# A change to a kernel

A Trainium2 kernel in raw Bass. Each change is traced through the code before it is run; then its result is given, and at the end why.

## The inputs

From the reference program:

~~~python
kernel_name = 'mk_prb_d2_jaxref_r8_e28b7a'
~~~

The reference program's inputs, by name, type and shape:

~~~text
L0_attn_tokens: float32 [4, 1024, 128]
L0_attn_wq: float32 [8, 128, 64]
L0_attn_wk: float32 [8, 128, 64]
L0_attn_wv: float32 [8, 128, 64]
L0_attn_wo: float32 [8, 64, 128]
L0_attn_w_lr: float32 [128, 2]
L0_attn_w_target: float32 [128, 128]
L0_attn_w_gates: float32 [128, 8]
L0_attn_rms_w: float32 [128]
L0_ffn_W_r: float32 [128, 128]
L0_ffn_W_k: float32 [128, 128]
L0_ffn_W_v: float32 [128, 128]
L0_ffn_mu_r: float32 [128]
L0_ffn_mu_k: float32 [128]
L1_attn_W_in: float32 [128, 384]
L1_attn_W_ctrl: float32 [128, 136]
L1_attn_b_ctrl: float32 [136]
L1_attn_w_q: float32 [128, 1, 4]
L1_attn_w_k: float32 [128, 1, 4]
L1_attn_w_v: float32 [128, 1, 4]
L1_attn_W_out: float32 [128, 128]
L1_attn_b_out: float32 [128]
L1_attn_ramp_logit: float32 [128]
L1_ffn_w1: float32 [512, 128]
L1_ffn_b1: float32 [512]
L1_ffn_w2: float32 [128, 512]
L1_ffn_b2: float32 [128]
~~~

## The kernel

This version passes the check below. Parts that the changes do not touch are left out, as marked.

~~~python
from contextlib import ExitStack
import concourse.bass as bass
from concourse import mybir
ALU = mybir.AluOpType
ACT = mybir.ActivationFunctionType
AX = mybir.AxisListType
F32 = mybir.dt.float32
BF16 = mybir.dt.bfloat16
ds = bass.ds
P = 128
EPS_LN = 1e-5
EPS_RMS = 1.1920928955078125e-07
MASKED = -1e30
Z_MIN = -44.0
def build(nc, A, out):
    B, N, D = A["L0_attn_tokens"].shape
    H, _, E = A["L0_attn_wq"].shape
    NT = N // P
    TILES = B * NT
    QUADS = TILES // 4
    PAIRS = H // 2
    STEPS = B * PAIRS
    UNITS = 2 * NT
# ... lines 24 to 30 left out
    FT = A["L1_ffn_w1"].shape[0] // P
    assert E1 == SUB == 32 and B == 4 and NB == 4
    x_dram = A["L0_attn_tokens"].rearrange("b (t p) d -> p (b t) d", p=P)
    out_dram = out.rearrange("b (t p) d -> p (b t) d", p=P)
    with ExitStack() as ctx:
        def sb(name, shape, dt=F32):
            return ctx.enter_context(nc.sbuf_tensor(name, shape, dt))
        sems = {}
        shared = {}
        for family, steps in {
            "conv": [f"conv{i}_{k}" for k in (2, 1, 0) for i in range(3)] + [f"conv{i}_done" for i in range(3)],
            "join": ["T2_raw", "T0_ready", "Z0_ready", "Tx0_ready"]
            + [f"{x}{k}_ready" for k in (1, 2, 3) for x in ("Z", "T", "Tx")] + ["Z4_ready", "Tx4_ready"],
            "state": ["St0_ready", "St1_ready", "St2_ready", "St3_ready"],
            "norm": ["sq_ready", "ss_raw", "ss_ready", "rn_a", "rn_b", "rn_ready"],
            "control": ["ctl_raw", "ctl_ready", "al_ready"],
            "read": ["rd_ready", "rsq_ready", "rss_raw", "rss_ready", "rrs_a", "rrs_b", "rrs_ready", "rdn_ready"],
            "qkv_done": [f"qkv{i}_done" for i in range(3)],
            "ffn_done": [f"ffn{t}_done" for t in range(FT)],
            "tok_turned": [f"tok{i}_turned" for i in range(3)],
            "join_products": [f"{x}{k}_done" for k in range(4) for x in ("Y", "ZY")],
            "AS_done": [f"AS{q}_done" for q in range(NB)],
            "qkv_ready": [f"qkv{i}_ready" for i in range(3)],
            "sigmoid": ["sg_e", "sg_l", "sg_ready"],
            "ce": [f"ce{i}_{x}" for x in ("e", "l", "s") for i in range(3)],
            "silu": [f"silu{i}_ready" for i in range(3)],
            "h_ready": [f"h{t}_ready" for t in range(FT)],
            "Bx_ready": [f"Bx{k}_ready" for k in range(4)],
# ... lines 59 to 64 stand in the diff
                shared[step] = (family, len(steps), i)
        def count(name, s):
            _, per, i = shared.get(name, (name, 1, 0))
            return s * per + (i + 1)
        def S(name):
            name = shared.get(name, (name,))[0]
            if name not in sems:
                sems[name] = ctx.enter_context(nc.semaphore(name))
            return sems[name]
        ps_all = ctx.enter_context(nc.psum_tensor("ps_all", [P, 8, 512], F32))
        def bank(i, n=1):
            return ps_all[:, i, :] if n == 1 else ps_all[:, i:i + n, :].rearrange("p b n -> p (b n)")
        X = sb("X", [P, TILES, D])
        stats = sb("stats", [P, TILES, 6])
        mean = sb("mean", [P, TILES])
        var = sb("var", [P, TILES])
        ve = sb("ve", [P, TILES])
        rstd = sb("rstd", [P, TILES])
        rms2 = sb("rms2", [P, TILES])
        rrms = sb("rrms", [P, TILES])
        ident = sb("ident", [P, P])
        identb = sb("identb", [P, P], BF16)
        causal = sb("causal", [P, P], BF16)
        w_in = sb("w_in", [P, 3 * D])
        w_ctrl = sb("w_ctrl", [P, CT])
        w_out = sb("w_out", [P, D])
        b_ctrl = sb("b_ctrl", [P, CT])
        b_out_sb = sb("b_out", [P, D])
# ... lines 93 to 95 left out
        conv_w = sb("conv_w", [P, 3, 4])
        w1T = sb("w1T", [P, FT * P])
        w2T = sb("w2T", [P, FT, D])
        masks = sb("masks", [P, 2 * P + NB + 8 * SUB])
        upto = masks[:, 0:P]
        beyond = masks[:, P:2 * P]
        in_block = masks[:, 2 * P:2 * P + NB]
        compact = masks[:, 2 * P + NB:].rearrange("p (k j) -> p k j", j=SUB)
        eye, below, upto_c = compact[:, 0, :], compact[:, 1, :], compact[:, 2, :]
        merge = compact[:, 3:8, :]
        persistent = sb
        l0 = ExitStack()
        def sb(name, shape, dt=F32):
            return l0.enter_context(nc.sbuf_tensor(name, shape, dt))
        wv_sb = sb("wv_sb", [P, H, E])
        wg_sb = sb("wg_sb", [P, H])
        rms_w = sb("rms_w", [P, 1])
        wqk = sb("wqk", [P, 2, 2 * E])
        wo_sb = sb("wo_sb", [P, PAIRS, D])
        w3 = sb("w3", [P, 3, D])
        w3T = sb("w3T", [P, 3, D])
        mu = sb("mu", [P, 4])
        TT = sb("TT", [P, B * N])
        V = sb("V", [P, TILES, H * E])
        G = sb("G", [P, TILES, H])
        Pbuf = sb("Pbuf", [P, 4, N])
        PT = sb("PT", [P, 2, N])
        Qp = sb("Qp", [P, 2, N])
# ... lines 124 to 129 stand in the diff
        rs = sb("rs", [P, UNITS])
        rinv = sb("rinv", [P, UNITS])
        gs = sb("gs", [P, 4, 2])
        xn = Pbuf[:, 0, 0:512].rearrange("p (t d) -> p t d", t=4)
        tn = Pbuf[:, 0, 512:1024].rearrange("p (t d) -> p t d", t=4)
        xT = sb("xT", [P, 2, 1 + 512])
        tS = sb("tS", [P, 2, 512])
        xr = Pbuf[:, 1, 512:1024]
        xk = Pbuf[:, 2, 0:512]
        tmr = Pbuf[:, 2, 512:1024]
        tmk = Pbuf[:, 3, 0:512]
        kr = Pbuf[:, 3, 512:1024]
        ka = PT[:, 0, 0:512]
        er = PT[:, 0, 512:1024]
        fo = PT[:, 1, 512:1024]
        eg = sb("eg", [P, 2, 32])
        w12 = sb("w12", [P, 2, 512])
        w12s = sb("w12s", [P, 2, 512])
        alpha = sb("alpha", [P, FT + 1])
        l0.close()
        sb = persistent
        xn1 = sb("xn1", [P, B, D])
        x1T = sb("x1T", [P, 512])
        qkv_in = sb("qkv_in", [P, 3, B, 3 + P])
        cy = sb("cy", [P, 3, B, P])
        ce = sb("ce", [P, 3, B, P])
        tok = sb("tok", [P, 3, B, D])
        sq = sb("sq", [P, 2, B, D])
# ... lines 158 to 211 left out
        def _(sp):
            for b in range(B):
                sp.dma_start(X[:, b * NT:(b + 1) * NT, :], x_dram[:, b * NT:(b + 1) * NT, :]).then_inc(S("x_loaded"), 16)
# ... lines 215 to 223 left out
                sp.dma_start(dst[:, :], A["L1_attn_" + name]).then_inc(S("l1_loaded"), 16)
            for name, dst in (("L1_attn_b_ctrl", b_ctrl), ("L1_attn_b_out", b_out_sb), ("L1_attn_ramp_logit", ramp),
                              ("L1_ffn_b2", b2row)):
                sp.dma_start(dst[:, :], A[name].partition_broadcast(P)).then_inc(S("l1_loaded"), 16)
            sp.dma_start(masks[:, :], A["masks"]).then_inc(S("l1_loaded"), 16)
            for t in range(FT):
                sp.dma_start(b1col[:, t:t + 1], A["L1_ffn_b1"][t * P:(t + 1) * P].rearrange("(p a) -> p a", a=1)).then_inc(S("l1_loaded"), 16)
            for i, name in enumerate(("w_q", "w_k", "w_v")):
                sp.dma_start(conv_w[:, i, :], A["L1_attn_" + name].rearrange("d a k -> d (a k)")).then_inc(S("l1_loaded"), 16)
            sp.dma_start(w12[:, 0, :].rearrange("p (t d) -> p t d", t=FT),
                         A["L1_ffn_w1"].rearrange("(t p) d -> p t d", p=P)).then_inc(S("w12_loaded"), 16)
            sp.dma_start(w12[:, 1, :], A["L1_ffn_w2"]).then_inc(S("w12_loaded"), 16)
            def load_qk(p):
                sp.dma_start(wqk[:, 0, :].rearrange("d (h e) -> d h e", h=2),
                             A["L0_attn_wq"][ds(p * 2, 2)].rearrange("h d e -> d h e")).then_inc(S("wqk_loaded"), 16)
                sp.dma_start(wqk[:, 1, :].rearrange("d (h e) -> d h e", h=2),
                             A["L0_attn_wk"][ds(p * 2, 2)].rearrange("h d e -> d h e")).then_inc(S("wqk_loaded"), 16)
            load_qk(0)
            with sp.Fori(0, STEPS) as n:
                nxt = sp.snap(((n + 1) % PAIRS))
                sp.wait_ge(S("proj_done"), n + 1)
                load_qk(nxt)
            sp.wait_ge(S("wqk_loaded"), 32 * (STEPS + 1))
            with sp.Fori(0, NT) as s:
                sp.wait_ge(S("res_ready"), s + 1)
                sp.dma_start(out_dram.rearrange("p (g t) d -> p g t d", g=B)[:, :, ds(s, 1), :].rearrange("p g a d -> p g (a d)"),
                             res[:, :, :]).then_inc(S("stored"), 16)
            sp.wait_ge(S("stored"), 16 * (NT + 1))
# ... lines 252 to 257 stand in the diff
            g.wait_ge(S("ident_zero"), 2)
            g.affine_select(out=ident[:, :], in_=ident[:, :], compare_op=ALU.not_equal, fill=1.0,
                            base=0, pattern=[[-1, P]], channel_multiplier=1).then_inc(S("ident_set"), 1)
            g.affine_select(out=causal[:, :], in_=causal[:, :], compare_op=ALU.is_ge, fill=MASKED,
                            base=0, pattern=[[-1, P]], channel_multiplier=1).then_inc(S("causal_set"), 1)
            g.wait_ge(S("ident_set"), 1)
            g.tensor_copy(identb[:, :], ident[:, :]).then_inc(S("causal_set"), 1)
            g.wait_ge(S("mu_loaded"), 32)
            for c in (0, 2):
                g.tensor_scalar(mu[:, c + 1:c + 2], mu[:, c:c + 1], -1.0, 1.0, ALU.mult, ALU.add).then_inc(S("mu_set"), 1)
            g.wait_ge(S("mu_set"), 2)
            def shift(i, qd):
                g.wait_ge(S("xT_ready"), i + 1)
                g.tensor_tensor(tmr, xT[:, qd, 0:512], mu[:, 1:2].to_broadcast([P, 512]), ALU.mult)
                g.tensor_tensor(tmk, xT[:, qd, 0:512], mu[:, 3:4].to_broadcast([P, 512]), ALU.mult).then_inc(S("shift_ready"), 1)
                g.wait_ge(S("tS_ready"), i + 1)
                g.tensor_copy(TT[:, ds(i * 512, 512)], tS[:, qd, :]).then_inc(S("TT_ready"), 1)
            def group(i, qd, ahead=True):
                g.wait_ge(S("kr_ready"), i + 1)
                g.tensor_tensor(ka, kr, kr, ALU.mult).then_inc(S("ka_ready"), 1)
                if ahead:
                    shift(i + 1, 1 - qd)
            shift(0, 0)
            with g.Fori(0, B - 1) as b:
                group(b * 2, 0)
                group(b * 2 + 1, 1)
            group(QUADS - 2, 0)
            group(QUADS - 1, 1, False)
            g.wait_ge(S("sign_ready"), 3)
            g.wait_ge(S("alpha_ready"), 2)
            for t in range(FT):
                g.tensor_tensor(w12s[:, 0, t * D:(t + 1) * D], w12s[:, 0, t * D:(t + 1) * D],
                                alpha[:, t:t + 1].to_broadcast([P, D]), ALU.mult)
            g.tensor_tensor(w12s[:, 1, :], w12s[:, 1, :], alpha[:, FT:FT + 1].to_broadcast([P, FT * P]),
                            ALU.mult).then_inc(S("bin_step"), 1)
            g.wait_ge(S("bin_step"), 1)
# ... lines 294 to 299 stand in the diff
            g.memset(ones[:, :], 1.0)
            g.memset(qkv_in[:, :, :, :], 0.0)
            g.memset(la_wide[:, :], 0.0).then_inc(S("l1_zero"), 1)
            g.memset(St[:, :, :, :], 0.0)
            g.memset(res[:, :, :], 0.0).then_inc(S("stored"), 16)
            g.memset(Bx[:, 0, :, :], 0.0)
            g.memset(Tx[:, :, :], 0.0)
            g.memset(Bx[:, 1, :, :], 0.0)
            g.memset(Px[:, :, :], 0.0)
            g.memset(Ax[:, :, :, :], 0.0)
            g.memset(gam_t[:, :, :], 0.0).then_inc(S("l1_zero"), 1)
            g.wait_ge(S("l1_zero"), 1)
            def tt(out, a, b, op, done=None):
                ins = g.tensor_tensor(out, a, b, op)
                if done:
                    ins.then_inc(S(done), 1)
            def over(ap, shape, at):
                return ap.unsqueeze(at).to_broadcast(shape)
            G3 = [P, GH, SUB]
            G4 = [P, B, H1, SUB]
            def front_gates(s, p):
                for i in range(3):
                    g.wait_ge(S(f"ce{i}_s"), count(f"ce{i}_s", s))
                    tt(cy[:, i, :, :], cy[:, i, :, :], ce[:, i, :, :], ALU.mult, f"silu{i}_ready")
                bt = sg[:, :, H1:2 * H1]
                tt(gam_b[:, :, :].rearrange("p (g h) j -> p g h j", g=B), over(bt, G4, 3),
                   below.unsqueeze(1).unsqueeze(1).to_broadcast(G4), ALU.mult, "bm_ready")
                tt(ogr[:, p, :, :], sg[:, :, 2 * H1:], over(ramp[:, :], [P, B, D], 1), ALU.mult, "ogr_ready")
                g.wait_ge(S("tok_ready"), count("tok_ready", s))
# ... lines 329 to 331 left out
                tt(laG[:, :, :], over(la.rearrange("p g h -> p (g h)"), G3, 2), over(below, G3, 1), ALU.mult, "laG_ready")
                tt(laX[:, :, :].rearrange("p g (h e) -> p g h e", h=H1), over(la, G4, 3),
                   ones[:, :].unsqueeze(1).unsqueeze(1).to_broadcast(G4), ALU.mult, "laX_ready")
            def front_decays(s, p):
                bt = sg[:, :, H1:2 * H1]
                g.wait_ge(S("gam_ready"), count("gam_ready", s))
                g.wait_ge(S("bm_ready"), count("bm_ready", s))
                tt(gam_m[:, :, :], gam[:, :, :], over(upto_c, G3, 1), ALU.mult, "gam_m_ready")
                tt(gam_b[:, :, :], gam_b[:, :, :], gam[:, :, :], ALU.mult, "gam_b_ready")
# ... lines 341 to 346 left out
                tt(Rv[:, p, :, SUB:], kn, over(bD[:, :], G3, 2), ALU.mult, "Rv_ready")
                tt(Qd[:, p, :, :], qn, over(dec[:, p, 0:16], G3, 2), ALU.mult, "Qd_ready")
# ... lines 349 to 358 left out
            with g.Fori(0, NT // 2 - 1) as i:
                front(i * 2 + 1, 1)
                front(i * 2 + 2, 0)
            front(NT - 1, 1)
        @block.scalar
        def _(act):
            act.wait_ge(S("w3_turned"), 1)
            act.activation(w3T[:, :, :], bank(0)[:, 0:384].rearrange("p (i d) -> p i d", i=3), ACT.Copy).then_inc(S("w3T_ready"), 1)
# ... lines 367 to 371 left out
            def first_root(y, x, t, nth):
                act.wait_ge(S("root_in"), nth)
                act.activation(t, x, ACT.Ln).then_inc(S("root_log"), 1)
                act.wait_ge(S("root_log"), nth)
# ... lines 376 to 379 left out
            def turned_x(i, qd):
                act.wait_ge(S("xn_turned"), i + 1)
                if qd == 1:
                    act.wait_ge(S("xT_ready"), i)
                    act.activation(xT[:, 1, 0:1], xT[:, 0, 512:513], ACT.Copy)
                act.activation(xT[:, qd, 1:513], bank(0), ACT.Copy).then_inc(S("xT_ready"), 1)
            def group(i, qd, ahead=True):
                def values(k):
                    act.wait_ge(S("v_done"), i * 4 + (k * 2 + 1))
                    act.activation(V[:, ds(i * 4 + k * 2, 1), :].rearrange("p a n -> p (a n)"),
                                   bank(6), ACT.Copy).then_inc(S("V_even"), 1)
                act.wait_ge(S("k_done"), i + 1)
                act.activation(kr, bank(2), ACT.Relu).then_inc(S("kr_ready"), 1)
                act.wait_ge(S("z_ready"), i * 2 + 1)
                act.activation(eg[:, qd, :], eg[:, qd, :], ACT.Exp, scale=-1.0).then_inc(S("z_exp"), 1)
                act.wait_ge(S("z_ready"), i * 2 + 2)
                act.activation(er, er, ACT.Exp, scale=-1.0).then_inc(S("z_exp"), 1)
                if ahead:
                    turned_x(i + 1, 1 - qd)
                values(0)
                act.wait_ge(S("z_exp"), i * 2 + 2)
                act.activation(eg[:, qd, :], eg[:, qd, :], ACT.Ln, bias=1.0).then_inc(S("z_log"), 1)
                act.activation(er, er, ACT.Ln, bias=1.0).then_inc(S("z_log"), 1)
                values(1)
                act.wait_ge(S("z_log"), i * 2 + 2)
                act.activation(er, er, ACT.Exp, scale=-1.0).then_inc(S("z_sigmoid"), 1)
                act.activation(eg[:, qd, :], eg[:, qd, :], ACT.Exp, scale=-1.0).then_inc(S("z_sigmoid"), 1)
            turned_x(0, 0)
            with act.Fori(0, B - 1) as b:
                group(b * 2, 0)
                group(b * 2 + 1, 1)
# ... lines 411 to 417 stand in the diff
            qk_evac(1)
            with act.Fori(0, STEPS) as n:
                for k in range(UNITS + 2):
                    if k < UNITS:
                        W = (k // 2 + 1) * P
                        if k >= 4:
                            act.wait_ge(S("PT_turned"), n * UNITS + (k - 3))
                        act.wait_ge(S("max_ready"), n * UNITS + (k + 1))
                        act.activation(Pbuf[:, k % 4, 0:W], bank(2 * (k % 2), 2)[:, 0:W], ACT.Exp,
                                       bias=nb[:, k:k + 1], accum_out=rs[:, k:k + 1]).then_inc(S("exp_done"), 1)
                    if k >= 2 and (k - 2) // 2 >= 4:
                        u = k - 2
                        W = (u // 2 + 1) * P
                        act.wait_ge(S("PT_turned"), n * UNITS + (u + 1))
                        act.wait_ge(S("pv_done"), n * UNITS + (u - 1))
                        act.activation(PT[:, u % 2, 512:W], bank(5)[:, 0:W - 512], ACT.Copy).then_inc(S("PT_hi"), 1)
                    if k in (10, UNITS + 1):
                        half = int(k != 10)
# ... lines 436 to 441 stand in the diff
            def cp(s, out, src, done, after=None, func=ACT.Copy, **kw):
                if after:
                    act.wait_ge(S(after), count(after, s))
                ins = act.activation(out, src, func, **kw)
                if done:
                    ins.then_inc(S(done), 1)
            def spread(s, dst, src, done, after):
                act.wait_ge(S(after), count(after, s))
                for q in range(NB):
                    r = slice(q * SUB, (q + 1) * SUB)
                    ins = act.activation(dst[r, :, q * SUB:(q + 1) * SUB], src[r, :, :], ACT.Copy)
                ins.then_inc(S(done), 1)
            def f_x1T(s):
                cp(s, x1T[:, :], bank(0), "x1T_ready", "xn1_turned")
                act.activation(qkv_in[:, :, :, 0:3].rearrange("p i g k -> p (i g) k"),
                               qkv_in[:, :, :, P:P + 3].rearrange("p i g k -> p (i g) k"), ACT.Copy).then_inc(S("halo_ready"), 1)
            def f_qkv(s):
                act.wait_ge(S("halo_ready"), count("halo_ready", s))
                for i in range(3):
                    act.wait_ge(S(f"qkv{i}_done"), count(f"qkv{i}_done", s))
                    act.activation(cy[:, i, :, :], bank(1 + i).rearrange("p (g t) -> p g t", g=B), ACT.Copy,
                                   scale=conv_w[:, i, 3:4])
                    act.activation(qkv_in[:, i, :, 3:], bank(1 + i).rearrange("p (g t) -> p g t", g=B),
                                   ACT.Copy).then_inc(S(f"qkv{i}_ready"), 1)
            def f_sigmoid_e(s):
                cp(s, sg[:, :, :], ctl[:, :, :], "sg_e", "ctl_ready", ACT.Exp, scale=-1.0)
                for i in range(3):
                    cp(s, ce[:, i, :, :], ce[:, i, :, :], f"ce{i}_e", f"conv{i}_done", ACT.Exp, scale=-1.0)
# ... lines 470 to 500 left out
            def b_maps(s):
                act.wait_ge(S("Ac_ready"), count("Ac_ready", s))
                for h in range(H1):
                    r = slice(h * E1, (h + 1) * E1)
                    ins = act.activation(Ax[r, :, :, h * E1:(h + 1) * E1].rearrange("p q g e -> p (q g) e"),
                                         Ac[r, :, :, :].rearrange("p q g e -> p (q g) e"), ACT.Copy)
# ... lines 507 to 551 left out
            with act.Fori(0, NT // 2 - 1) as i:
                round_of(i * 2, 0, True)
                round_of(i * 2 + 1, 1, True)
            round_of(NT - 2, 0, True)
            round_of(NT - 1, 1, False)
        @block.tensor
        def _(pe):
# ... lines 559 to 596 left out
                    if t >= 2:
                        pe.wait_ge(S("V_odd" if t % 2 else "V_even"), i * 2 + 1)
                    pe.matmul(bank(6 + t % 2), tS[:, qd, t * P:(t + 1) * P],
                              wv_sb[:, :, :].rearrange("p h e -> p (h e)"), start=True, stop=True).then_inc(S("v_done"), 1)
                pe.wait_ge(S("ka_ready"), i + 1)
                for t in range(4):
                    ins = pe.matmul(bank(4)[:, t * P:(t + 1) * P], ka[:, t * P:(t + 1) * P], w3T[:, 2, :],
                                    start=True, stop=True)
                ins.then_inc(S("v2_done"), 1)
                if ahead:
                    gates(i + 1, 1 - qd)
            turn(0)
            gates(0, 0)
            with pe.Fori(0, B - 1) as b:
                group(b * 2, 0)
                group(b * 2 + 1, 1)
            group(QUADS - 2, 0)
            group(QUADS - 1, 1, False)
            def project(i, c_first):
                b_next = i // PAIRS
                for c in range(2):
                    ins = pe.matmul(bank(2 * c_first + c), wqk[:, c_first, :],
                                    TT[:, ds(b_next * N + c * 512, 512)], start=True, stop=True)
                return ins
            pe.wait_ge(S("V_even"), TILES // 2)
            pe.wait_ge(S("V_odd"), TILES // 2)
            pe.wait_ge(S("TT_ready"), QUADS)
            pe.wait_ge(S("x_ffn"), QUADS)
# ... lines 625 to 634 stand in the diff
                for k in range(UNITS + 3):
                    if k < UNITS:
                        ib, hh = divmod(k, 2)
                        if k == 0:
                            pe.wait_ge(S("qk_act"), n + 1)
                            pe.wait_ge(S("qk_dve"), n + 1)
                        if k >= 2:
                            pe.wait_ge(S("exp_done"), n * UNITS + (k - 1))
                        for c in range(ib // 4 + 1):
                            w = min(512, (ib + 1) * P - c * 512)
                            last = c == ib // 4
                            ins = pe.matmul(bank(2 * (k % 2) + c)[:, 0:w], Qp[:, hh, ib * P:(ib + 1) * P],
                                            K[:, c * 512:c * 512 + w], start=True, stop=not last)
                        d0 = (ib % 4) * P
# ... lines 649 to 663 stand in the diff
                        pe.wait_ge(S("exp_done"), n * UNITS + (u + 1))
                        for j in range(u // 2 + 1):
# ... lines 666 to 671 stand in the diff
                        half = int(k != 10)
                        pe.wait_ge(S("Sx_ready"), n * 2 + (half + 1))
                        if half:
                            pe.wait_ge(S("OT_ready"), n * 2 + 1)
                        for t in range(4):
                            ins = pe.transpose(bank(7 - half)[:, t * P:(t + 1) * P],
                                               Sx[:, t, :, :].rearrange("p h e -> p (h e)"), ident[:, :])
                        ins.then_inc(S("R_turned"), 1)
                    if 3 <= k:
                        u = k - 3
                        ib, hh = divmod(u, 2)
# ... lines 683 to 688 stand in the diff
                        if u >= 8:
                            pe.wait_ge(S("PT_hi"), n * 8 + (u - 7))
                        for j in range(ib + 1):
                            ins = pe.matmul(bank(6 + ib // 4)[64 * hh:64 * hh + 64, (ib % 4) * P:(ib % 4 + 1) * P],
                                            Vp[:, j, 64 * hh:64 * hh + 64], PT[:, u % 2, j * P:(j + 1) * P],
                                            start=(j == 0), stop=(j == ib))
                        ins.then_inc(S("pv_done"), 1)
# ... lines 696 to 702 stand in the diff
            pe.wait_ge(S("bin_ready"), 1)
            pe.wait_ge(S("qk_act"), STEPS + 1)
            pe.wait_ge(S("qk_dve"), STEPS + 1)
            for i in range(2):
                for t in range(FT):
                    ins = pe.transpose(bank(i)[:, t * P:(t + 1) * P], w12[:, i, t * P:(t + 1) * P], ident[:, :])
            ins.then_inc(S("bin_done"), 1)
            pe.wait_ge(S("l1_loaded"), 16 * 15)
            pe.wait_ge(S("bin_turned"), 2)
            pe.wait_ge(S("l1_zero"), 1)
            def wait(s, *names):
                for name in names:
                    pe.wait_ge(S(name), count(name, s))
            def wait_small(s, *names):
                pe.wait_ge(S("l1_zero"), 1)
                wait(s, *names)
            def f_xn(s):
                wait(s, "xn1_ready")
                for g in range(B):
                    ins = pe.transpose(bank(0)[:, g * P:(g + 1) * P], xn1[:, g, :], ident[:, :])
                ins.then_inc(S("xn1_turned"), 1)
            def f_qkv(s):
                wait(s, "x1T_ready")
                for i in range(3):
                    pe.matmul(bank(1 + i), w_in[:, i * D:(i + 1) * D], x1T[:, :], start=True, stop=True).then_inc(S(f"qkv{i}_done"), 1)
            def f_control(s):
                wait(s, "qkv0_ready")
                for g in range(B):
# ... lines 731 to 738 left out
            def f_decay(s):
                wait(s, "laG_ready", "tok_ready")
# ... lines 741 to 743 left out
                wait(s, "laX_ready")
# ... lines 745 to 797 left out
            def b_w(s, p):
                wait(s, "Tx4_ready", "Rv_ready")
# ... lines 800 to 897 left out
            with pe.Fori(0, NT // 2 - 1) as i:
                round_of(i * 2, 0, True)
                round_of(i * 2 + 1, 1, True)
            round_of(NT - 2, 0, True)
            round_of(NT - 1, 1, False)
        @block.vector
        def _(v):
            def row_moments(name, raw="stats_raw"):
                even, odd = stats[:, :, 1], stats[:, :, 4]
                v.wait_ge(S(raw), B)
                v.tensor_tensor(mean[:, :], even, odd, ALU.add).then_inc(S(name), 1)
                v.tensor_tensor(ve[:, :], even, odd, ALU.subtract).then_inc(S(name), 1)
                v.tensor_tensor(rms2[:, :], stats[:, :, 2], stats[:, :, 5], ALU.add).then_inc(S(name), 1)
# ... lines 911 to 914 left out
                v.scalar_tensor_tensor(var[:, :], rms2[:, :], 1.0 / D, ve[:, :], ALU.mult, ALU.add).then_inc(S("stats_done"), 1)
            def tile_stats(q, name):
                for t in range(NT):
                    ins = v.bn_stats(stats[:, ds(q * NT + t, 1), :].rearrange("p a s -> p (a s)"),
                                     X[:, ds(q * NT + t, 1), :].rearrange("p a d -> p (a d)"))
                ins.then_inc(S(name), 1)
            def refine_root(y, x, t, nth):
                v.wait_ge(S("root_exp"), nth)
                v.tensor_tensor(t, y, y, ALU.mult).then_inc(S("root_step"), 1)
                v.wait_ge(S("root_step"), nth * 3 - 2)
                v.scalar_tensor_tensor(t, t, -0.5, x, ALU.mult, ALU.mult).then_inc(S("root_step"), 1)
                v.wait_ge(S("root_step"), nth * 3 - 1)
                v.scalar_tensor_tensor(y, t, 1.5, y, ALU.add, ALU.mult).then_inc(S("root_step"), 1)
                v.wait_ge(S("root_step"), nth * 3)
            v.wait_ge(S("x_loaded"), 16 * B)
            with v.Fori(0, B) as q:
# ... lines 931 to 933 left out
            v.tensor_scalar(ve[:, :], var[:, :], EPS_LN, None, ALU.add).then_inc(S("root_in"), 1)
# ... lines 935 to 939 left out
            v.tensor_scalar(ve[:, :], ve[:, :], EPS_RMS, None, ALU.add).then_inc(S("root_in"), 1)
# ... lines 941 to 943 left out
            def normalise(i):
                for t in range(4):
                    ins = v.tensor_scalar(xn[:, t, :], X[:, ds(i * 4 + t, 1), :].rearrange("p a d -> p (a d)"),
                                          mean[:, ds(i * 4 + t, 1)], rstd[:, ds(i * 4 + t, 1)],
# ... lines 948 to 950 left out
                for t in range(4):
                    ins = v.tensor_scalar(tn[:, t, :], xn[:, t, :], rrms[:, ds(i * 4 + t, 1)], None, ALU.mult)
# ... lines 953 to 956 left out
            def values(i, k):
                v.wait_ge(S("v_done"), i * 4 + (k * 2 + 2))
                v.tensor_copy(V[:, ds(i * 4 + (k * 2 + 1), 1), :].rearrange("p a n -> p (a n)"),
                              bank(7)).then_inc(S("V_odd"), 1)
            def mixed(i, qd):
                v.wait_ge(S("shift_ready"), i + 1)
                v.scalar_tensor_tensor(xr, xT[:, qd, 1:513], mu[:, 0:1], tmr, ALU.mult, ALU.add)
                v.scalar_tensor_tensor(xk, xT[:, qd, 1:513], mu[:, 2:3], tmk, ALU.mult, ALU.add).then_inc(S("xrk_ready"), 1)
            def group(i, qd, ahead=True):
# ... lines 966 to 981 left out
                v.tensor_tensor(X[:, ds(i * 4, 4), :], X[:, ds(i * 4, 4), :], fo.rearrange("p (t d) -> p t d", t=4),
                                ALU.add).then_inc(S("x_ffn"), 1)
                v.wait_ge(S("z_sigmoid"), i * 2 + 2)
                v.tensor_scalar(G[:, ds(i * 4, 4), :], eg[:, qd, :].rearrange("p (t h) -> p t h", t=4), 1.0, None,
# ... lines 986 to 989 left out
            with v.Fori(0, B - 1) as b:
                group(b * 2, 0)
                group(b * 2 + 1, 1)
            group(QUADS - 2, 0)
            group(QUADS - 1, 1, False)
            v.wait_ge(S("w12_loaded"), 32)
            v.tensor_reduce(alpha[:, 0:FT], w12[:, 0, :].rearrange("p (t d) -> p t d", t=FT), AX.X, ALU.add,
                            apply_absolute_value=True)
            v.tensor_reduce(alpha[:, FT:FT + 1], w12[:, 1, :], AX.X, ALU.add, apply_absolute_value=True).then_inc(S("alpha_sum"), 1)
# ... lines 999 to 1002 left out
            v.tensor_scalar(ramp[:, :], ramp[:, :], 1.0, None, ALU.add).then_inc(S("ramp_step"), 1)
            v.wait_ge(S("ramp_step"), 1)
            v.reciprocal(ramp[:, :], ramp[:, :]).then_inc(S("ramp_ready"), 1)
            def copy_v(i, pr):
                v.tensor_scalar(Vp[:, :, :], V[:, ds((i // PAIRS) * NT, NT), ds(pr * 2 * E, 2 * E)], 1.0, None,
# ... lines 1008 to 1010 left out
            v.tensor_scalar(Vp[:, :, :], V[:, 0:NT, 0:2 * E], 1.0, None, ALU.mult).then_inc(S("Vp_ready"), 1)
            v.wait_ge(S("proj_done"), 1)
            v.tensor_copy(K[:, :], bank(2, 2)).then_inc(S("qk_dve"), 1)
            v.wait_ge(S("x_ffn"), QUADS)
            v.memset(gs[:, 0, 0:1], 0.0).then_inc(S("x1_done"), 1)
            with v.Fori(0, B) as batch:
                tile0 = v.snap(batch * NT)
                with v.Fori(0, PAIRS) as pr:
                    n = v.snap(batch * PAIRS + pr)
                    nxt = v.snap((n + 1) % STEPS)
                    nxt_pair = v.snap((n + 1) % PAIRS)
                    for k in range(UNITS + 2):
                        if k < UNITS:
                            W = (k // 2 + 1) * P
                            v.wait_ge(S("scores_done"), n * UNITS + (k + 1))
                            v.tensor_reduce(nb[:, k:k + 1], bank(2 * (k % 2), 2)[:, 0:W], AX.X, ALU.max,
                                            negate=True).then_inc(S("max_ready"), 1)
                        if k >= 2:
                            u = k - 2
                            W = min(512, (u // 2 + 1) * P)
                            if u >= 2:
                                v.wait_ge(S("pv_done"), n * UNITS + (u - 1))
                            v.wait_ge(S("PT_turned"), n * UNITS + (u + 1))
                            v.tensor_copy(PT[:, u % 2, 0:W], bank(4)[:, 0:W]).then_inc(S("PT_lo"), 1)
                        if k in (9, UNITS + 1):
                            half = int(k != 9)
                            v.wait_ge(S("exp_done"), n * UNITS + (8 * half + 8))
                            v.reciprocal(rinv[:, 8 * half:8 * half + 8], rs[:, 8 * half:8 * half + 8]).then_inc(S("gs_step"), 1)
                            v.wait_ge(S("gs_step"), n * 4 + (2 * half + 1))
                            v.tensor_tensor(gs[:, :, :], rinv[:, 8 * half:8 * half + 8].rearrange("p (t h) -> p t h", h=2),
                                            G[:, ds(tile0 + 4 * half, 4), ds(pr * 2, 2)], ALU.mult).then_inc(S("gs_step"), 1)
                            v.wait_ge(S("gs_step"), n * 4 + (2 * half + 2))
                            v.tensor_copy(Sx[:, :, :, :], gs[:, :, :].unsqueeze(3).to_broadcast([P, 4, 2, E])).then_inc(S("Sx_ready"), 1)
                        if k == 12:
                            v.wait_ge(S("pv_done"), n * UNITS + 8)
                            v.wait_ge(S("R_ready"), n * 2 + 1)
                            v.tensor_tensor(OT[:, 0:512], bank(6), R[:, 0, :], ALU.mult).then_inc(S("OT_ready"), 1)
                    v.wait_ge(S("proj_done"), n + 2)
                    v.tensor_copy(K[:, :], bank(2, 2)).then_inc(S("qk_dve"), 1)
                    v.wait_ge(S("pv_done"), n * UNITS + UNITS)
# ... lines 1051 to 1059 stand in the diff
            row_moments("row_step2", "stats_raw2")
            v.wait_ge(S("stats_done"), 2)
            v.tensor_scalar(ve[:, :], var[:, :], EPS_LN, None, ALU.add).then_inc(S("root_in"), 1)
            refine_root(rstd[:, :], ve[:, :], rms2[:, :], 3)
            v.wait_ge(S("bin_done"), 1)
            v.tensor_copy(w1T[:, :], bank(0)).then_inc(S("bin_turned"), 1)
            v.tensor_copy(w2T[:, :, :].rearrange("p t d -> p (t d)"), bank(1)).then_inc(S("bin_turned"), 1)
            v.wait_ge(S("l1_zero"), 1)
            XS = X[:, :, :].rearrange("p (g t) d -> p g t d", g=B)
            MS = mean[:, :].rearrange("p (g t) -> p g t", g=B)
            RS = rstd[:, :].rearrange("p (g t) -> p g t", g=B)
            def wait(s, *names):
                for name in names:
                    v.wait_ge(S(name), count(name, s))
            def over(ap, shape, at):
                return ap.unsqueeze(at).to_broadcast(shape)
            def flat(t):
                return t.rearrange("p g j -> p (g j)")
            def by_head(t, h):
                return t.rearrange("p (g h) j -> p g h j", g=B)[:, :, h, :]
            G3 = [P, GH, SUB]
            def f_xn(s):
                for g in range(B):
                    ins = v.tensor_scalar(xn1[:, g, :], XS[:, g, ds(s, 1), :].rearrange("p a d -> p (a d)"),
                                          MS[:, g, ds(s, 1)], RS[:, g, ds(s, 1)], ALU.subtract, ALU.mult)
                ins.then_inc(S("xn1_ready"), 1)
            def f_control(s):
                wait(s, "ctrl_done")
                for i in range(2):
                    ins = v.tensor_tensor(ctl[:, 2 * i:2 * i + 2, :], bank(i)[:, 0:2 * CT].rearrange("p (g c) -> p g c", g=2),
                                          over(b_ctrl[:, :], [P, 2, CT], 1), ALU.add)
# ... lines 1091 to 1093 left out
            def f_alpha(s):
                wait(s, "sg_ready")
                v.tensor_scalar(al[:, :, :], sg[:, :, 0:H1], 0.98, 0.01, ALU.mult, ALU.add).then_inc(S("al_ready"), 1)
            def f_conv(s, k):
                for i in range(3):
                    wait(s, f"qkv{i}_ready" if k == 2 else f"conv{i}_{k + 1}")
                    v.scalar_tensor_tensor(cy[:, i, :, :], qkv_in[:, i, :, k:k + P], conv_w[:, i, k:k + 1],
                                           cy[:, i, :, :], ALU.mult, ALU.add).then_inc(S(f"conv{i}_{k}"), 1)
# ... lines 1102 to 1110 left out
            def f_residual(s, p):
                wait(s, "ffn_out")
                v.tensor_tensor(acc[:, p, :, :].unsqueeze(2), XS[:, :, ds(s, 1), :], bank(2).rearrange("p (g a d) -> p g a d", g=B, a=1),
                                ALU.add).then_inc(S("acc_ready"), 1)
                wait(s, "acc_ready")
                v.tensor_tensor(acc[:, p, :, :], acc[:, p, :, :], over(b2row[:, :], [P, B, D], 1), ALU.add).then_inc(S("acc2_ready"), 1)
            def refine(y, x, t, names, s, last):
# ... lines 1118 to 1122 left out
                v.scalar_tensor_tensor(y, t, 1.5, y, ALU.add, ALU.mult).then_inc(S(last), 1)
            def f_sums(s):
# ... lines 1125 to 1129 left out
                v.tensor_reduce(ss[:, :, :], sq[:, :, :, :].rearrange("p i g (h e) -> p i (g h) e", e=E1), AX.X, ALU.add).then_inc(S("ss_raw"), 1)
# ... lines 1131 to 1139 left out
            def f_gam_t(s):
                wait(s, "gam_m_ready")
                v.transpose(flat(gam_t[:, :, :]), flat(gam_m[:, :, :])).then_inc(S("gam_t_ready"), 1)
            def f_kk(s, p):
                wait(s, "kk_done", "gam_b_ready")
# ... lines 1145 to 1175 left out
            def b_pw(s, p):
                wait(s, "PW_done", "Qd_ready")
# ... lines 1178 to 1194 left out
            def b_state(s):
                wait(s, "St0_ready", "Bc_ready")
                for q in range(NB):
                    wait(s, f"AS{q}_done")
                    v.tensor_tensor(St[:, q + 1, :, :], bank(4)[:, 0:P].rearrange("p (g j) -> p g j", g=B),
                                    Bc[:, q, :, :], ALU.add).then_inc(S(f"St{q + 1}_ready"), 1)
            def b_read(s):
                wait(s, "MS_done", "Ov_ready")
                for h in range(H1):
                    ins = v.tensor_tensor(by_head(rd[:, :, :], h), bank(4 + h)[:, 0:P].rearrange("p (g j) -> p g j", g=B), by_head(Ov[:, :, :], h), ALU.add)
                ins.then_inc(S("rd_ready"), 1)
            def b_read_sums(s):
# ... lines 1207 to 1209 left out
                v.tensor_reduce(rss[:, :], rsq, AX.X, ALU.add).then_inc(S("rss_raw"), 1)
                wait(s, "rss_raw")
                v.tensor_scalar(rss[:, :], rss[:, :], 1.0 / E1, 1e-6, ALU.mult, ALU.add).then_inc(S("rss_ready"), 1)
# ... lines 1213 to 1217 left out
            def b_out(s, p):
                wait(s, "out_done")
                v.tensor_tensor(ao[:, :, :], bank(7).rearrange("p (g d) -> p g d", g=B), over(b_out_row, [P, B, D], 1),
                                ALU.add).then_inc(S("ao1"), 1)
                wait(s, "ao1", "ogr_ready")
# ... lines 1223 to 1225 left out
                v.tensor_tensor(res[:, :, :], acc[:, p, :, :], ao[:, :, :], ALU.add).then_inc(S("res_ready"), 1)
# ... lines 1227 to 1280 left out
            with v.Fori(0, NT // 2 - 1) as i:
                round_of(i * 2, 0, True)
                round_of(i * 2 + 1, 1, True)
            round_of(NT - 2, 0, True, False)
            round_of(NT - 1, 1, False, False)
# ... lines 1286 to 1321 left out
~~~

## The check

Each version is built for the chip and then run in the instruction-level simulator with its race detector on. The run must end, and the outputs must be finite and agree with the reference within bounds. A version can fail by a data race, a semaphore race, a deadlock, NaN or inf, wrong values, a read of memory that it has not written, or a refusal by the build. The simulator fills memory that was never written with NaN and refuses most reads of bytes that still belong to an earlier tile.

## Change 1, to the kernel above

~~~diff
--- before.py
+++ after.py
@@ -59,6 +59,10 @@
             "Y_ready": [f"Y{k}_ready" for k in range(4)],
             "Bm_ready": [f"Bm{k}_ready" for k in range(4)],
             "roots": ["rn_l", "rn_e"],
+            "log_decays_ready": ["laG_ready", "laX_ready"],
+            "gam_masked": ["gam_m_ready", "gam_b_ready"],
+            "decayed": ["Rv_ready", "Qd_ready"],
+            "betas_ready": ["bm_ready", "ogr_ready"],
             "read_roots": ["rrs_l", "rrs_e"],
         }.items():
             for i, step in enumerate(steps):
@@ -124,6 +128,7 @@
         K = sb("K", [P, N])
         Vp = sb("Vp", [P, NT, 2 * E])
         OT = sb("OT", [P, N])
+        share = sb("share", [P, N])
         R = sb("R", [P, 2, 512])
         Sx = sb("Sx", [P, 4, 2, E])
         nb = sb("nb", [P, UNITS])
@@ -252,6 +257,7 @@
         @block.gpsimd
         def _(g):
             g.memset(ident[:, :], 0.0).then_inc(S("ident_zero"), 1)
+            g.memset(share[:, :], 0.0).then_inc(S("share_ready"), 1)
             g.memset(causal[:, :], 0.0).then_inc(S("ident_zero"), 1)
             g.memset(Qp[:, :, :], 0.0).then_inc(S("q_zero"), 1)
             g.memset(xT[:, 0, 0:1], 0.0).then_inc(S("halo_zero"), 1)
@@ -294,6 +300,13 @@
             g.tensor_tensor(w12s[:, :, :], w12s[:, :, :], w12[:, :, :], ALU.subtract).then_inc(S("bin_step"), 1)
             g.wait_ge(S("bin_step"), 2)
             g.tensor_tensor(w12[:, :, :], w12[:, :, :], w12s[:, :, :], ALU.add).then_inc(S("bin_ready"), 1)
+            g.wait_ge(S("x_ffn"), QUADS)
+            with g.Fori(0, B) as batch:
+                with g.Fori(0, PAIRS) as pr:
+                    g.wait_ge(S("share_ready"), batch * PAIRS + (pr + 2))
+                    rows = X[:, ds(batch * NT, NT), :]
+                    g.tensor_tensor(rows, rows, share[:, :].rearrange("p (t d) -> p t d", t=NT),
+                                    ALU.add).then_inc(S("x1_done"), 1)
             g.wait_ge(S("x1_done"), 1 + STEPS)
             g.wait_ge(S("bin_turned"), 2)
             g.wait_ge(S("ramp_ready"), 1)
@@ -411,7 +424,7 @@
             group(QUADS - 2, 0)
             group(QUADS - 1, 1, False)
             def qk_evac(nth):
-                act.wait_ge(S("proj_done"), nth)
+                act.wait_ge(S("q_proj_done"), nth)
                 act.activation(Qp[0:64, 0, :], bank(0, 2)[0:64, :], ACT.Copy, scale=SCALE)
                 act.activation(Qp[64:128, 1, :], bank(0, 2)[64:128, :], ACT.Copy, scale=SCALE).then_inc(S("qk_act"), 1)
             act.wait_ge(S("q_zero"), 1)
@@ -436,6 +449,9 @@
                         act.wait_ge(S("R_turned"), n * 2 + (half + 1))
                         act.activation(R[:, half, :], bank(7 - half), ACT.Copy).then_inc(S("R_ready"), 1)
                 qk_evac(n + 2)
+                act.wait_ge(S("x1_done"), n + 1)
+                act.wait_ge(S("wo_done"), n + 1)
+                act.activation(share[:, :], bank(6, 2), ACT.Copy).then_inc(S("share_ready"), 1)
             first_root(rstd[:, :], ve[:, :], rms2[:, :], 3)
             act.wait_ge(S("x1_done"), 1 + STEPS)
             act.wait_ge(S("l1_zero"), 1)
@@ -625,10 +641,10 @@
             pe.wait_ge(S("causal_set"), 2)
             pe.wait_ge(S("wo_loaded"), 16)
             pe.wait_ge(S("wqk_loaded"), 32)
-            for c in (0, 1):
+            for c, done in ((0, "q_proj_done"), (1, "proj_done")):
                 for j in range(2):
                     ins = pe.matmul(bank(2 * c + j), wqk[:, c, :], TT[:, j * 512:(j + 1) * 512], start=True, stop=True)
-            ins.then_inc(S("proj_done"), 1)
+                ins.then_inc(S(done), 1)
             with pe.Fori(0, STEPS) as n:
                 nxt = pe.snap((n + 1) % STEPS)
                 pr = pe.snap(n % PAIRS)
@@ -649,15 +665,9 @@
                         ins = pe.matmul(bank(2 * (k % 2) + ib // 4)[:, d0:d0 + P], identb[:, :], causal[:, :],
                                         start=False, stop=True)
                         ins.then_inc(S("scores_done"), 1)
-                    if k == UNITS:
-                        pe.wait_ge(S("wqk_loaded"), n * 32 + 64)
-                        pe.wait_ge(S("exp_done"), n * UNITS + (UNITS - 1))
-                        project(nxt, 0)
                     if 2 <= k < UNITS + 2:
                         u = k - 2
-                        if u == 0:
-                            pe.wait_ge(S("x1_done"), n + 1)
-                        else:
+                        if u > 0:
                             pe.wait_ge(S("PT_lo"), n * UNITS + u)
                             if u - 1 >= 8:
                                 pe.wait_ge(S("PT_hi"), n * 8 + (u - 8))
@@ -666,6 +676,10 @@
                             ins = pe.transpose(bank(4 + j // 4)[:, (j % 4) * P:(j % 4 + 1) * P],
                                                Pbuf[:, u % 4, j * P:(j + 1) * P], ident[:, :])
                         ins.then_inc(S("PT_turned"), 1)
+                    if k == UNITS:
+                        pe.wait_ge(S("wqk_loaded"), n * 32 + 64)
+                        pe.wait_ge(S("exp_done"), n * UNITS + (UNITS - 1))
+                        project(nxt, 0).then_inc(S("q_proj_done"), 1)
                     if k == UNITS + 1:
                         project(nxt, 1).then_inc(S("proj_done"), 1)
                     if k in (10, UNITS + 1):
@@ -683,6 +697,7 @@
                         pe.wait_ge(S("causal_set"), 2)
                         if u == 0:
                             pe.wait_ge(S("Vp_ready"), n + 1)
+                            pe.wait_ge(S("share_ready"), n + 1)
                         if u == 8:
                             pe.wait_ge(S("R_ready"), n * 2 + 1)
                         pe.wait_ge(S("PT_lo"), n * UNITS + (u + 1))
@@ -696,7 +711,7 @@
                 for ib in range(NT):
                     if ib % 4 == 0:
                         pe.wait_ge(S("OT_ready"), n * 2 + (ib // 4 + 1))
-                    ins = pe.matmul(bank(4 + ib // 4)[:, (ib % 4) * P:(ib % 4 + 1) * P], OT[:, ib * P:(ib + 1) * P],
+                    ins = pe.matmul(bank(6 + ib // 4)[:, (ib % 4) * P:(ib % 4 + 1) * P], OT[:, ib * P:(ib + 1) * P],
                                     wo_sb[:, ds(pr, 1), :].rearrange("p a d -> p (a d)"), start=True, stop=True)
                 ins.then_inc(S("wo_done"), 1)
             pe.wait_ge(S("x1_done"), 1 + STEPS)
@@ -1051,9 +1066,6 @@
                     v.wait_ge(S("R_ready"), n * 2 + 2)
                     v.tensor_tensor(OT[:, 512:1024], bank(7), R[:, 1, :], ALU.mult).then_inc(S("OT_ready"), 1)
                     copy_v(nxt, nxt_pair)
-                    v.wait_ge(S("wo_done"), n + 1)
-                    v.tensor_tensor(X[:, ds(tile0, NT), :], X[:, ds(tile0, NT), :],
-                                    bank(4, 2).rearrange("p (t d) -> p t d", t=NT), ALU.add).then_inc(S("x1_done"), 1)
                 v.wait_ge(S("x1_done"), batch * PAIRS + (PAIRS + 1))
                 tile_stats(batch, "stats_raw2")
             v.wait_ge(S("x1_done"), 1 + STEPS)
~~~

### Trace

1. The diff, hunk by hunk.
   - Four new semaphore families: `log_decays_ready`, `gam_masked`, `decayed`, `betas_ready`.
   - New SBUF tensor `share` [P, N] among the l0 tensors.
   - GpSimd memset of `share`, incrementing `share_ready`.
   - GpSimd now adds `share` into `X` and increments `x1_done`.
   - `qk_evac` waits on `q_proj_done`.
   - ScalarE copies banks 6 and 7 into `share` at the end of each step.
   - The first projection increments two semaphores.
   - `project(nxt, 0)` moves after the transposes of `k == UNITS` and increments `q_proj_done`. The `x1_done` wait of u = 0 is removed.
   - PE waits on `share_ready` before the first PV matmul.
   - The output projection goes to `bank(6 + ib // 4)` instead of banks 4 and 5.
   - VectorE loses its add into `X`.

2. Shared families: can one increment stand in for another? `count` gives s*2+1 for the first name and s*2+2 for the second. In the printed GpSimd code, `bm_ready` precedes `ogr_ready`, `laG_ready` precedes `laX_ready`, `gam_m_ready` precedes `gam_b_ready`, and `Rv_ready` precedes `Qd_ready`. Each pair is incremented once per step by a single engine. At s = 0 the values are 1 and 2, at s = 1 they are 3 and 4, at the last step 2*NT-1 and 2*NT. The page on PSUM states that the GpSimd queue is strict FIFO. Printed waits go through `count`. Some waits on other names stand in lines left out.

3. `share` contents and order. The memset raises `share_ready` to 1. ScalarE's first copy must follow it. PE at n = 0, u = 0 executes `pe.wait_ge(S("share_ready"), n + 1)`, that is 1, before the PV matmuls. It later increments `wo_done` to 1, on which ScalarE waits. The chain memset, PE, ScalarE closes that write pair.

4. `share` and `X` over the steps. At n = 0 ScalarE waits for `x1_done` >= 1, which VectorE's memset of `gs` supplies, and raises `share_ready` to 2. GpSimd waits for batch*PAIRS + pr + 2 = 2, adds, and raises `x1_done` to 2. At n = 1 ScalarE needs `x1_done` >= 2, so the copy cannot overtake the add. At n = STEPS-1 the add raises `x1_done` to STEPS+1, the value of the later waits `1 + STEPS`. VectorE's `tile_stats(batch, ...)` waits for batch*PAIRS + PAIRS + 1, which is the last add of that batch. GpSimd reads SBUF only, and [P, NT, D] equals N columns because D = P in the views used. The operands are legal.

5. Aliasing after `l0.close()`: what did VectorE's old `x1_done` increment cover? It followed `copy_v`, which writes `Vp`, an l0 tensor. GpSimd's layer-1 memsets now wait on `x1_done` from GpSimd itself, but also on `g.wait_ge(S("bin_turned"), 2)`. VectorE increments `bin_turned` after the last `copy_v` in its FIFO. The last `Qp` write precedes the `share` copy on ScalarE. Those stale writes stay ordered.

6. Projection split. `project(nxt, 0)` writes banks 0 and 1 after `exp_done` >= n*UNITS + 15, so the k = 14 scores have been read. `qk_evac(n + 2)` waits for `q_proj_done` n+2: one increment before the loop and n+1 within it. ScalarE has run exp k = 15 before that, which needed `scores_done` 16, so the Qp readers are done. Banks 2 and 3 are rewritten at k = 17 after the u = 15 transposes waited for `exp_done` 16. The next scores wait for `qk_act` and `qk_dve`. This part holds.

7. Banks 6 and 7 across the step boundary. ScalarE reads both for `share`. PE's first write there in step n+1 is the PV matmul of u = 0 at k = 3, after `share_ready` >= n+2. That is ScalarE's copy of step n. The R transposes at k = 10 come later. Closed.

8. Banks 6 and 7 within the step: who reads bank 6 before the output projection overwrites it?
   - For `half` = 0, at k = 10, the turned R goes to bank 7. VectorE reads bank 6 at k = 12 for `OT[:, 0:512]` and raises `OT_ready` to n*2+1.
   - For `half` = 1, at k = UNITS+1 = 17, PE waits for `OT_ready` n*2+1 and transposes into `bank(7 - half)`, which is bank 6, raising `R_turned` to n*2+2.
   - ScalarE then executes `act.activation(R[:, half, :], bank(7 - half), ACT.Copy)`, reading all 512 columns of bank 6 and raising `R_ready` to n*2+2.
   - The output projection at ib = 0 to 3 now writes bank 6. Its wait at ib = 0 is `OT_ready` n*2 + 1, already satisfied at k = 12.

9. Does any other PE wait order that write after ScalarE's read? After the R transposes at k = 17, PE runs PV of u = 14, waiting for `PT_lo` n*16+15 and `PT_hi` n*8+7. At k = 18 it runs PV of u = 15, waiting for `PT_lo` n*16+16 and `PT_hi` n*8+8. `PT_lo` 16 comes from VectorE's copy at k = 17, before that engine sets `Sx`. `PT_hi` 8 comes from ScalarE at k = 17 with u = 15, and its block stands before the R copy in ScalarE's queue. So it completes without the R copy. The `R_ready` wait on PE, at u = 8, asks only for n*2+1, the copy of half 0. No wait asks PE for `R_ready` n*2+2 before ib = 0.

10. What about ib = 4? There `OT_ready` n*2+2 is required. VectorE gives it after `R_ready` n*2+2 and after reading bank 7, so bank 7 is safe. The four bank 6 matmuls are issued before that wait. In the old text they went to bank 4, last read by VectorE's `PT_lo` 16, which PE had waited for. The move to bank 6 therefore removed the protection.

11. With numbers at n = 0: ScalarE reads bank 6 between `R_turned` = 2 and `R_ready` = 2. PE may write bank 6 as soon as PV u = 15 is queued, with `OT_ready` = 1. The PV matmuls between only take time; they order nothing against ScalarE. The PSUM page says a TensorE write and a ScalarE read of the same bank and quadrant at once is a collision, and that the hardware does not arbitrate. Both cover all 128 partitions and the same columns.

12. Deadlock: ScalarE's end-of-step wait on `x1_done` n+1 depends on GpSimd reaching its loop, after `sign_ready` and `alpha_ready`. Their producers are in lines left out, so this is not decided here. No cycle appears in the printed lines: `wo_done` needs OT, OT needs R, and ScalarE issues the R copy before its own `wo_done` wait.

13. Weighing. The accounting for `share`, the families and the projection split holds. The unordered pair of step 8 exists in every step, whatever the timing: ScalarE's read of bank 6 for R half 1 against PE's matmuls of ib 0 to 3. A detector that follows semaphore order should report it in the first step. Wrong values would need PE's write to come before the end of ScalarE's read, the race only the missing order, so the race is met first. The forecast is a data race on PSUM bank 6.

Verdict before the run: it fails with a data race (chance of passing: 5 in 100).

### Result

The version failed with a data race.

~~~text
PsumBankConflict: PSUM bank conflict (core 0): PE WRITE(ps_all) and the earlier Activation READ(ps_all) both use PSUM bank 6, partitions 0-31, and nothing orders them: the earlier instruction is Activation instruction #120 and engine PE is only synchronized with Activation instructions through #119.
Prior Instruction I-689 : ACT Activation wait:S[R_turned]>=R[Activation_tmp_686] out=[dt.float32@R_set+512:[[1024, 128], [1, 512]]] in=[dt.float32@ps_all_set+3072:[[4096, 128], [1, 512]], 0, 1, 0] func=ActivationFunctionType.Copy  update:S[R_ready]++1
Current Instruction I-1855 :  PE Matmult out=[dt.float32@ps_all_set+3072:[[4096, 128], [1, 128]]] in=[dt.float32@wo_sb_set:R[PE_tmp_1853][[512, 128], [1, 128]], dt.float32@OT_set:[[1024, 128], [1, 128]]] start_tensor_calc=True stop_tensor_calc=True tile_size=(128, 128) tile_position=(0, 0) 
~~~

## Trying a fix

Steps 8 and 9 found it. Activation instruction #120 is the half 1 copy of bank 6 into `R`; I-1855 is the output projection's first matmul, synchronized only through #119. PE needs `R_ready` n*2+2 before `ib` 0; the existing `OT_ready` wait protects bank 7 already.

~~~diff
--- before.py
+++ after.py
@@ -709,4 +709,5 @@
                                             start=(j == 0), stop=(j == ib))
                         ins.then_inc(S("pv_done"), 1)
+                pe.wait_ge(S("R_ready"), n * 2 + 2)
                 for ib in range(NT):
                     if ib % 4 == 0:
~~~

`R_ready` rises twice per step, so n*2+2 counts exactly the half 1 copy and PE's bank 6 write follows it. No cycle arises: PE issues the R transposes and last PV matmuls beforehand, and ScalarE copies before waiting for `wo_done`. Banks 4 and 5 are covered by `PT_lo` and `PT_hi`, `OT` by later `pv_done` waits. Waits in left-out lines remain the main risk. Chance of passing: 85 in 100.

The patched version passed the check.

The run confirms that the pair on bank 6 is now ordered and that no second fault shows in the simulator; it was not run on a chip. The patch cures the fault and keeps the whole change. PE's matmuls of `ib` 0 to 3 now wait for ScalarE's half 1 copy; in the passing kernel they wrote bank 4 and needed no such wait. By the code, waiting for `OT_ready` n*2+2 before `ib` 0 would order the pair too, since VectorE raises it after its own wait for `R_ready` n*2+2; that was not run. The families and the projection split passed only together with the rest.

## Why change 1 failed

The rule that decides, from the Trainium skill's page on PSUM, is that a TensorE write and a ScalarE read of one bank and quadrant must be ordered by a semaphore. In the passing kernel the projection of `ib` 0 to 3 wrote bank 4, whose last reader raised the `PT_lo` that PE had awaited. On a chip an overlap raises `PSUM_COLLISION`, and the colliding read mostly returns wrong data; whether these two overlap in time was not measured.

The trace in hindsight. The forecast was right, and steps 8 to 10 decided it. Step 11 is too broad where it says that the PV matmuls order nothing against ScalarE: the one of u = 15 waits for `PT_hi` n*8+8, which orders PE after ScalarE's instructions through #119, but not after the R copy, #120.

Step 12 left the producers behind `sign_ready` and `alpha_ready` open, and step 2 noted waits in lines left out; the passing run of the patched version settles both for the simulator. The trace never closed the removed `x1_done` wait at u = 0. From the second step on the code does: banks 4 and 5 have no projection left in them, and PE had awaited the last `PT_lo` and `PT_hi`. In the first step PE has waited for `x_ffn` QUADS and `qk_dve` 1; earlier uses of these banks stand partly in left-out lines, so there the passing run settles it, for the simulator.

To carry over. When a matmul output moves to another PSUM bank, list the last earlier access, read or write, that each other engine makes to that bank in the same quadrants, and check that PE waits for that access's own increment, or for one ordered after it; a wait on an earlier increment from the same engine does not cover it.
